# A change to a kernel

A Trainium2 kernel in raw Bass. Each change is traced through the code before it is run; then its result is given, and at the end why.

## The inputs

From the reference program:

~~~python
kernel_name = 'mk_hybrid_d1_jaxref_r8_4f3e2b'
~~~

The reference program's inputs, by name, type and shape:

~~~text
L0_attn_a_x: float32 [2, 1024, 128]
L0_attn_a_Wq1: float32 [128, 128]
L0_attn_a_Wq2: float32 [128, 128]
L0_attn_a_Wk1: float32 [128, 128]
L0_attn_a_Wk2: float32 [128, 128]
L0_attn_a_Wv: float32 [128, 256]
L0_attn_a_Wc: float32 [256, 128]
L0_attn_a_lq1: float32 [16, 8]
L0_attn_a_lk1: float32 [16, 8]
L0_attn_a_lq2: float32 [16, 8]
L0_attn_a_lk2: float32 [16, 8]
L0_attn_b_Wq: float32 [128, 1024]
L0_attn_b_Wk: float32 [128, 1024]
L0_attn_b_Wv: float32 [128, 1024]
L0_attn_b_Wo: float32 [1024, 128]
L0_attn_b_Wa: float32 [128, 16]
L0_attn_b_ba: float32 [16]
L0_ffn_router_w: float32 [8, 128]
L0_ffn_w_gate: float32 [8, 128, 512]
L0_ffn_w_up: float32 [8, 128, 512]
L0_ffn_w_down: float32 [8, 512, 128]
~~~

## The kernel

This version passes the check below. Parts that the changes do not touch are left out, as marked.

~~~python
import math
from contextlib import ExitStack
import concourse.bass as bass
from concourse import mybir
F32 = mybir.dt.float32
BF16 = mybir.dt.bfloat16
U32 = mybir.dt.uint32
ALU = mybir.AluOpType
ACT = mybir.ActivationFunctionType
AX = mybir.AxisListType
P = 128
LAMBDA_INIT = 0.8 - 0.6 * math.exp(-0.3 * (2 - 1))
# ... lines 13 to 18 left out
    def __init__(self, eng, sem, base=0):
        self.eng, self.sem, self.n, self.base = eng, sem, 0, base
    def link(self, ins):
        self.n += 1
        ins.then_inc(self.sem, 1)
        self.eng.wait_ge(self.sem, self.base + self.n)
def from_(t, lo):
    return not isinstance(t, int) or t >= lo
# ... lines 27 to 29 left out
def layer_norm(nc, tag, X, XN, XNT, ident, NT, x_loaded=None, on_pool=None, on_pe=None, on_sync=None,
               tp=None, on_dve=None):
    with ExitStack() as ctx:
# ... lines 33 to 45 left out
        block = ctx.enter_context(nc.Block())
        if on_pool is not None:
            @block.gpsimd
            def _(pool):
                on_pool()
        if on_sync is not None:
            @block.sync
            def _(sp):
                on_sync(sp)
        @block.vector
        def _(dve):
            chain = Chain(dve, dve_step)
            if on_dve is not None:
                on_dve()
            for t in range(NT):
                if x_loaded is not None and t % 4 == 0:
                    dve.wait_ge(x_loaded[t // 4], 16)
                last = nc.vector.bn_stats(stats[:, t, :], X[:, t, :])
            chain.link(last)
            for t in range(NT):
                last = nc.vector.bn_aggr(mv[:, t, :], stats[:, t, :])
            chain.link(last)
            nc.vector.tensor_scalar_add(ve[:], mv[:, :, 1], LN_EPS).then_inc(var_ready, 1)
            dve.wait_ge(sd_ready, 1)
            chain.link(nc.vector.reciprocal(rstd[:], sd[:]))
            for t in range(NT):
                nc.vector.tensor_scalar(XN[:, t, :], X[:, t, :], mv[:, t, 0:1], rstd[:, t:t + 1],
                                        ALU.subtract, ALU.mult).then_inc(xn_ready, 1)
        @block.scalar
        def _(act):
            act.wait_ge(var_ready, 1)
            nc.scalar.activation(sd[:], ve[:], ACT.Sqrt).then_inc(sd_ready, 1)
            for q in range(NT // 4):
                act.wait_ge(tp_ready, q + 1)
                nc.scalar.activation(XNT[:, q * 512:(q + 1) * 512], tp[:, q % 2, :], ACT.Copy).then_inc(tp_free, 1)
        @block.tensor
        def _(pe):
            for t in range(NT):
                q = t // 4
                if t % 4 == 0 and q >= 2:
                    pe.wait_ge(tp_free, q - 1)
                pe.wait_ge(xn_ready, t + 1)
                last = nc.tensor.transpose(tp[:, q % 2, (t % 4) * P:(t % 4 + 1) * P], XN[:, t, :], ident[:])
                if t % 4 == 3:
                    last.then_inc(tp_ready, 1)
                if on_pe is not None and t % 4 == 3 and q:
                    pe.wait_ge(tp_free, q)
                    for j in range(4 * q - 4, 4 * q):
                        on_pe(j)
            if on_pe is not None:
                pe.wait_ge(tp_free, NT // 4)
                for j in range(NT - 4, NT):
                    on_pe(j)
def diff_attention(nc, X, W3, ident, identb, io, scratch, load_next):
    NB, NTOK, D, H, HS = 2, 1024, 128, 16, 8
    NT = NB * NTOK // P
    KB = NTOK // P
    G = NB * H // 2
    U = 4
    VW = 32
# ... lines 106 to 111 left out
    with ExitStack() as ctx:
        def sb(name, shape, dt=F32):
            return ctx.enter_context(nc.sbuf_tensor(name, shape, dt))
        def sem(name):
            return nc.alloc_semaphore(name)
# ... lines 117 to 138 left out
        with ExitStack() as c2:
            XNT = c2.enter_context(nc.sbuf_tensor("a_XNT", [P, NT * P], F32))
# ... lines 141 to 143 left out
            WV = c2.enter_context(nc.sbuf_tensor("a_WV", [P, 2 * P], F32))
            LQ = c2.enter_context(nc.sbuf_tensor("a_LQ", [P, 4, H, HS], F32))
# ... lines 146 to 156 left out
            with ExitStack() as c3:
                XN = c3.enter_context(nc.sbuf_tensor("a_XN", [P, NT, D], F32))
                vpad = nc.alloc_semaphore("a_vpad")
                rows_set = nc.alloc_semaphore("a_rows_set")
# ... lines 161 to 170 left out
                def fill_rows():
                    nc.gpsimd.memset(maskb[:], 0.0).then_inc(mask_zero, 1)
                    nc.gpsimd.wait_ge(mask_zero, 1)
                    nc.gpsimd.affine_select(out=maskb[:], in_=maskb[:], compare_op=ALU.is_ge, fill=NEG, base=0,
                                            pattern=[[0, 4], [-1, P]], channel_multiplier=1).then_inc(rows_set, 1)
# ... lines 176 to 189 left out
            with nc.Block() as block:
                @block.tensor
                def _(pe):
                    pe.wait_ge(w_loaded, 16 * 9)
                    pe.wait_ge(w_turned, 1)
                    for n, (att, qk, b, c) in enumerate(items):
                        if n >= 3:
                            pe.wait_ge(rest_ready, n - 2)
                        nc.tensor.matmul(pp[:, n % 3, :], WP[:, 2 * att + qk, :],
                                         XNT[:, b * NTOK + c * 512:b * NTOK + c * 512 + 512],
                                         start=True, stop=True).then_inc(qk_ready, 1)
                        t = n
                        if t >= 2:
                            pe.wait_ge(v_free, t - 1)
                        nc.tensor.matmul(pv[:, t % 2, 0:2 * P], XNT[:, t * P:(t + 1) * P], WV[:],
                                         start=True, stop=True).then_inc(v_ready, 1)
                @block.scalar
                def _(act):
                    act.wait_ge(lsum_ready, 1)
                    nc.scalar.activation(le[:], ls[:], ACT.Exp).then_inc(lexp_ready, 1)
                    for n in range(len(items) + 1):
                        if n < len(items):
                            act.wait_ge(qk_ready, n + 1)
                            nc.scalar.activation(part_of(n, 0), pp[:, n % 3, :], ACT.Copy).then_inc(p0_ready, 1)
                        if n:
                            act.wait_ge(rest_ready, n)
                            nc.scalar.activation(part_of(n - 1, 1), rest[:, (n - 1) % 3, :], ACT.Copy)\
                              .then_inc(p1_ready, 1)
# ... lines 218 to 244 left out
                def _(pool):
                    for n in range(len(items)):
                        pool.wait_ge(p1_ready, n + 1)
                        nc.gpsimd.tensor_tensor(part_of(n, 2), rest[:, n % 3, :], part_of(n, 1),
                                                ALU.subtract).then_inc(p2_ready, 1)
                @block.sync
                def _(sp):
                    sp.wait_ge(rows_set, 1)
                    for dst, src in ((identx, identb), (maskx, maskb)):
                        for base in HALF:
                            sp.dma_start(dst[64 - base:128 - base], src[base:base + 64]).then_inc(turned_over, 16)
                    for n, (att, qk, b, c) in enumerate(items):
                        if c == 0:
                            continue
                        sp.wait_ge(p2_ready, n + 1)
                        for part in range(3):
                            dst = QK[qk, part, :, b * 8:(b + 1) * 8, :, att, :]
                            sp.dma_start(dst.rearrange("d g h n -> d (g h) n"), parts[:, n // 2, part])\
                              .then_inc(parts_stored[b], 16)
                        if n == len(items) // 2 + 3:
                            sp.wait_ge(parts_stored[0], NSTORED)
                            load_operands(sp, 0, 0)
        with ExitStack() as c2:
# ... lines 268 to 279 left out
            s2_done, exp_done, mask_done, pv_done, pv_free = map(
# ... lines 281 to 324 left out
            with nc.Block() as block:
                @block.sync
                def _(sp):
                    sp.wait_ge(const_s, 1)
                    def m_store(g):
                        sp.wait_ge(s1_free, slot_of["turn", g, 0] + 1)
                        for a, base in enumerate(HALF):
                            for t in range(2):
                                sp.dma_start(QS[base + KR + t:base + KR + t + 1, g % NQ]
                                             .rearrange("o h (k q) -> o (h k) q", q=P),
                                             mrow[2 * KB * a:2 * KB * (a + 1), t]).then_inc(m_rows, 16)
                    load_operands(sp, 1, 1)
                    load_operands(sp, 2, 2)
                    sp.wait_ge(parts_stored[1], NSTORED)
                    m_store(0)
                    for g in range(1, G):
                        m_store(g)
                        if g + 2 < G:
                            sp.wait_ge(s2_done, g * N2 * U)
                            load_operands(sp, g + 2, (g + 2) % NQ)
                @block.tensor
                def _(pe):
                    def max_slot(n):
                        kind, g, i = slots[n]
# ... lines 349 to 351 left out
                        if kind == "turn":
                            pe.wait_ge(m_part, g + 1)
                            nc.tensor.transpose(S1[0:U * KB, b, 0, 0:P], mxc[:], ident[:]).then_inc(s1_done, 1)
# ... lines 355 to 383 left out
                    def score_pair(g, i, h):
                        s, pieces = g % NQ, t2[i]
                        for a, base in enumerate(HALF):
                            j = (g * N2 + i) * U + 2 * h + a
                            if j >= 3:
                                pe.wait_ge(exp_done, j - 2)
# ... lines 390 to 394 left out
                    def value_step(g, n, part):
# ... lines 396 to 409 left out
                        if part == 0:
# ... lines 411 to 415 left out
                            pe.wait_ge(exp_done, (g * N2 + step + 1) * U)
# ... lines 417 to 448 left out
                def _(act):
                    for b in range(NB):
                        act.wait_ge(parts_stored[b], NSTORED)
                    def sums_out(g, c):
                        act.wait_ge(pv_done, g * N2 + (N2 if c else END0 + 1))
                        nc.scalar.activation(OT[:, g, c * 512:(c + 1) * 512], PV[:], ACT.Copy).then_inc(pv_free, 1)
                    for n in range(G * N2):
                        g, i = divmod(n, N2)
                        for u in range(U):
# ... lines 458 to 461 left out
                            nc.scalar.activation(PB[:, j % NPB, :], S2[:, j % 3, :], ACT.Exp, scale=SC).then_inc(exp_done, 1)
# ... lines 463 to 468 left out
                def _(pool):
                    for g in range(G):
                        for i, k in masked:
                            n = g * N2 + i
                            pool.wait_ge(exp_done, (n + 1) * U)
                            first, col = n * U % NPB, t2[i][k][3]
                            tri = PB[:, first:first + U, col:col + P]
                            nc.gpsimd.affine_select(out=tri, in_=tri, compare_op=ALU.is_ge, fill=0.0, base=0,
                                                    pattern=[[0, U], [1, P]], channel_multiplier=-1).then_inc(mask_done, 1)
# ... lines 478 to 522 left out
        with ExitStack() as c2:
            def sb2(name, shape, dt=F32):
                return c2.enter_context(nc.sbuf_tensor(name, shape, dt))
# ... lines 526 to 534 left out
            TP = c2.enter_context(nc.psum_tensor("TP", [P, 16, 2, 2, 32], F32))
# ... lines 536 to 543 left out
            with nc.Block() as block:
                @block.sync
                def _(sp):
                    sp.dma_start(WC[:], io["Wc"].rearrange("(k p) n -> p k n", p=P)).then_inc(wc_loaded, 16)
                    load_next(sp)
# ... lines 549 to 582 left out
                def _(act):
                    for k in range(NP + 4):
                        _, p1, p2, _, p4, _ = stages(k)
                        if p2 is not None:
                            act.wait_ge(var_ready, p2 + 1)
                            nc.scalar.activation(sd[:, p2 % NB2], var[:, p2 % NB2], ACT.Sqrt).then_inc(sd_ready, 1)
                        if p4 is not None:
                            act.wait_ge(yt_done, p4 + 1)
                            nc.scalar.activation(ynT[:], YT[:], ACT.Copy).then_inc(ynt_ready, 1)
                        if p1 is not None:
                            act.wait_ge(yc_ready, p1 + 1)
                            nc.scalar.activation(sq[:, p1 % NB2], yc[:, p1 % NB2], ACT.Square).then_inc(sq_ready, 1)
                @block.gpsimd
                def _(pool):
                    def over_values(ap):
                        return ap.unsqueeze(3).to_broadcast([P, 16, 2, 16])
                    for k in range(NP + 3):
# ... lines 600 to 612 left out
                        if p0 is not None:
                            b = p0 % NB2
                            pool.wait_ge(tp_free, 2 * p0 + 2)
                            nc.gpsimd.tensor_tensor(y1[:, b], y1[:, b], y2[:, b], ALU.subtract).then_inc(y_ready, 1)
# ... lines 617 to 657 left out
class Router:
    E, TOPK, FF = 8, 2, 512
    NT = 16
    SLOTS = NT * TOPK + E - 1
def load_experts(nc, sp, W3, RW, io, loaded):
    E, FF = Router.E, Router.FF
# ... lines 664 to 671 left out
def moe(nc, tag, X, W3, RW, ident, io, scratch, experts_loaded, prefetch, store=None):
    E, FF, NT, SLOTS = Router.E, Router.FF, Router.NT, Router.SLOTS
    FK = FF // P
    NTOK, ROWS = NT * P, 2 * NT * P
# ... lines 676 to 681 left out
    with ExitStack() as ctx:
        def sb(name, shape, dt=F32):
            return ctx.enter_context(nc.sbuf_tensor(f"{tag}_{name}", shape, dt))
        def ps(name, shape):
            return ctx.enter_context(nc.psum_tensor(f"{tag}_{name}", shape, F32))
# ... lines 687 to 690 left out
        XN, XNT = sb("XN", [P, NT, P]), sb("XNT", [P, NT * P])
# ... lines 692 to 701 left out
        tiles, ends, base = (sb(k, [P, E]) for k in ("tiles", "ends", "base"))
# ... lines 703 to 713 left out
        XT, YP, LB = (ps(k, [P, 512]) for k in ("XT", "YP", "LB"))
# ... lines 715 to 736 left out
        with nc.Block() as block:
            @block.sync
            def _(sp):
                for q in range(NQ):
                    sp.wait_ge(xn_ready, TQ * q + TQ)
                    sp.dma_start(XD[q * TQ * P:(q + 1) * TQ * P, :].rearrange("(t p) d -> p t d", p=P), XN[:, quarter(q), :])\
                      .then_inc(xn_stored, 16)
                prefetch(sp)
                results_in(sp, 0)
                if store is not None:
                    for q in range(NQ):
                        sp.wait_ge(summed, q + 1)
                        store(sp, q)
            @block.gpsimd
            def _(pool):
# ... lines 752 to 763 left out
                nc.gpsimd.affine_select(out=tri[:], in_=tri[:], compare_op=ALU.is_gt, fill=0.0, base=0,
                                        pattern=[[1, P]], channel_multiplier=-1).then_inc(const_r, 1)
# ... lines 766 to 789 left out
            def _(pe):
# ... lines 791 to 834 left out
                def x_turn(s):
# ... lines 836 to 838 left out
                    nc.tensor.transpose(XT[:, 0:P], xs[:, s % XB], ident[:]).then_inc(xt_done, 1)
# ... lines 840 to 868 left out
            def _(act):
# ... lines 870 to 872 left out
                def turned_copy(q):
                    act.wait_ge(tp_done, q + 1)
                    nc.scalar.activation(XNT[:, q * 512:(q + 1) * 512], GP[:, q % 2, :], ACT.Copy).then_inc(tp_copied, 1)
# ... lines 876 to 884 left out
                nc.scalar.activation(far_exp[:], far[:], ACT.Exp).then_inc(far_exp_ready, 1)
                def x_copy(s):
                    act.wait_ge(xt_done, s + 1)
                    nc.scalar.activation(xt[:, s % 2], XT[:, 0:P], ACT.Copy).then_inc(xt_copied, 1)
# ... lines 889 to 917 left out
            def _(dve):
# ... lines 919 to 927 left out
                def normalise(q):
                    dve.wait_ge(sd_ready, q + 1)
                    chain.link(nc.vector.reciprocal(rstd[:, quarter(q)], sd[:, quarter(q)]))
                    for t in range(TQ * q, TQ * q + TQ):
                        nc.vector.tensor_scalar(XN[:, t, :], X[:, t, :], mv[:, t, 0:1], rstd[:, t:t + 1],
                                                ALU.subtract, ALU.mult).then_inc(xn_ready, 1)
# ... lines 934 to 960 left out
                nc.vector.tensor_tensor(far[:], top[:, :, 1], top[:, :, 0], ALU.subtract).then_inc(far_ready, 1)
# ... lines 962 to 984 left out
                nc.vector.tensor_scalar(marks[:, :, 1], marks[:, :, 2], iop[:, 0:1], None, ALU.mult).then_inc(marked, 1)
# ... lines 986 to 992 left out
                nc.vector.tensor_scalar(source[:], token[:], float(P), 0.0, ALU.subtract, ALU.max).then_inc(sourced, 1)
# ... lines 994 to 1009 left out
                def gate(s):
                    dve.wait_ge(silu_done, s + 1)
                    dve.wait_ge(u_done, s + 1)
                    nc.vector.tensor_tensor(hs[:, s % 2], gs[:, s % 2], UP[:, s % 2], ALU.mult).then_inc(h_ready, 1)
# ... lines 1014 to 1023 left out
                for q in range(NQ):
                    dve.wait_ge(gathered[q][0], 16)
                    for t in range(TQ * q, TQ * q + TQ):
                        last = nc.vector.scalar_tensor_tensor(out=X[:, t, :], in0=GB[:, q, 0, t % TQ],
                                                              scalar=wts[:, 0, t:t + 1], in1=X[:, t, :], op0=ALU.mult,
                                                              op1=ALU.add)
                    last.then_inc(first_added, 1)
                    dve.wait_ge(weighted, TQ * q + TQ)
# ... lines 1032 to 1038 stand in the diff
    EPS, SHIFT = 1e-6, 2.0
    with ExitStack() as ctx:
        def sb(name, shape, dt=F32):
            return ctx.enter_context(nc.sbuf_tensor("d_" + name, shape, dt))
        def sem(name):
            return nc.alloc_semaphore("d_" + name)
        XNT = sb("XNT", [P, NT * P])
# ... lines 1046 to 1117 stand in the diff
            ins = nc.tensor.matmul(ZP[:, t * H:(t + 1) * H], XNT[:, t * P:(t + 1) * P], WA[:], start=True, stop=True)
            if t == NT - 1:
                ins.then_inc(z_done, 1)
# ... lines 1121 to 1126 stand in the diff
                    nc.tensor.matmul(PA[:, bank, :], xc[:, b], W[:, c * 512:(c + 1) * 512], start=True, stop=True)\
                      .then_inc(proj_done, 1)
                def keys(n, b):
                    pe.wait_ge(xc_ready, n + 1)
                    for c in range(2):
                        if from_(n, 1):
                            pe.wait_ge(elu_done, n * 4 + (c - 1))
                        project_natural(b, c, WK, c)
                def values(n, b, c):
                    pe.wait_ge(elu_done, n * 4 + (c + 1))
                    project_natural(b, c, WV, c)
# ... lines 1138 to 1144 left out
                def keys_turn(n, b, c):
                    if c:
                        pe.wait_ge(kt_copied, n * 2 + 1)
                    else:
# ... lines 1149 to 1151 left out
                        elif n == 1:
                            pe.wait_ge(kt_copied, 2)
# ... lines 1154 to 1157 left out
                def outputs_turn(t, c):
                    if c:
                        pe.wait_ge(yt_copied, t * 2 + 1)
                    else:
                        pe.wait_ge(yn_done, t + 1)
                        pe.wait_ge(kt_copied, t * 2 + 4 if not isinstance(t, int) or t < NT - 1 else 2 * NT)
                    for j in range(4):
                        hp = 4 * c + j
                        last = nc.tensor.transpose(TR[:, j], YN[:, hp * P:(hp + 1) * P], ident[:])
                    last.then_inc(yt_done, 1)
                def project_out(t, half_updates):
                    pe.wait_ge(yt_copied, t * 2 + 2)
                    pe.wait_ge(supd_done, half_updates)
# ... lines 1171 to 1194 stand in the diff
                        pe.wait_ge(comb_done, t * 4 + i)
                    if from_(t, 1) and i % 2 == 0:
                        pe.wait_ge(supd_done, t * 2 + (i // 2 - 1))
                    for j in range(2):
                        hp = 2 * i + j
                        last = nc.tensor.matmul(OX[:, 2 * j * VW:2 * (j + 1) * VW], QT[:, b, hp, :],
                                                S[:, hp].rearrange("p h v -> p (h v)"), start=True, stop=True)
                    last.then_inc(inter_done, 1)
                def within_chunk(t, b, i):
# ... lines 1204 to 1210 stand in the diff
                    if c == 0:
                        pe.wait_ge(ks_done, t + 1)
                        if from_(t, 1):
                            pe.wait_ge(supd_done, t * 2)
                    elif from_(t, 1):
# ... lines 1216 to 1218 left out
                    for j in range(4):
                        for h in range(2):
                            hh = 2 * (4 * c + j) + h
                            last = nc.tensor.matmul(SU[64 * h:64 * h + 64, j * VW:(j + 1) * VW],
                                                    KS[:, b, hh * DH:(hh + 1) * DH], V1[:, b, hh, :],
# ... lines 1224 to 1233 stand in the diff
                        scores(t, b, i + 1)
                    elif not last:
                        scores(t + 1, 1 - b, 0)
# ... lines 1237 to 1258 left out
                        project_out(t - 1, t * 2 + 1)
                keys(0, 0)
                pe.wait_ge(la_ready, 1)
                laf = la[:].rearrange("p t h -> p (t h)")
                nc.tensor.matmul(LP[:, 0:NT * H], triu[:], laf, start=True, stop=True)
                nc.tensor.matmul(TP[:, 0:NT * H], ones[:], laf, start=True, stop=True).then_inc(l_done, 1)
                for c in range(2):
                    values(0, 0, c)
# ... lines 1267 to 1283 stand in the diff
                over_pairs(pe, 2, NT - 1, step)
                step(NT - 1, (NT - 1) % 2, last=True)
                for c in range(2):
# ... lines 1287 to 1289 left out
            @block.scalar
            def _(act):
                def exp_(n, k, j):
# ... lines 1293 to 1301 stand in the diff
                        act.wait_ge(intra_done, (n - 1) * 4)
                        act.wait_ge(su_done, (n - 1) * 2)
                    nc.scalar.activation(V1[:, b, 8 * c:8 * c + 8, 0:DH], PA[:, c].rearrange("p (h v) -> p h v", v=DH),
                                         ACT.Copy).then_inc(v_done, 1)
                def kt_copy(n, b, c):
# ... lines 1307 to 1330 stand in the diff
                    n, nb = t + 1, 1 - b
                    exp_decay(t, b, 1)
                    if not last:
# ... lines 1334 to 1348 left out
                nc.scalar.activation(ez[:], mz[:], ACT.Exp).then_inc(ez_ready, 1)
                act.wait_ge(ez1_ready, 1)
                nc.scalar.activation(lz[:], ez[:], ACT.Ln).then_inc(lz_ready, 1)
# ... lines 1352 to 1355 left out
                act.wait_ge(l_ready, 1)
                nc.scalar.activation(eL[:], L[:], ACT.Exp).then_inc(e_ready, 1)
                act.wait_ge(rem_ready, 1)
                nc.scalar.activation(wk[:], rem[:], ACT.Exp).then_inc(e_ready, 1)
                tp = TP[:, 0:NT * H].rearrange("p (t k h) -> p t k h", t=NT, h=2)
                for h in range(2):
                    q = slice(64 * h, 64 * h + 64)
                    nc.scalar.activation(dec[q], tp[q, :, :, h], ACT.Exp).then_inc(e_ready, 1)
# ... lines 1364 to 1374 stand in the diff
                over_pairs(act, 2, NT - 1, step)
                step(NT - 1, (NT - 1) % 2, last=True)
                yt_copy(NT - 1, 0)
                yt_copy(NT - 1, 1)
            @block.gpsimd
            def _(pool):
# ... lines 1381 to 1394 stand in the diff
                    if from_(t, 2):
                        pool.wait_ge(su_done, (t - 1) * 2)
                    nc.gpsimd.tensor_tensor(KS[:, b].rearrange("p (h v) -> p h v", v=DH),
                                            Kn[:, b].rearrange("p (h v) -> p h v", v=DH),
                                            wk[:, bass.ds(t, 1), :].rearrange("p o h -> p (o h)").unsqueeze(2)
                                            .to_broadcast([P, H, DH]), ALU.mult).then_inc(ks_done, 1)
                def state_decayed(t, c):
                    if from_(t, 1):
                        pool.wait_ge(supd_done, t * 2 + (c - 1))
                    q = slice(4 * c, 4 * c + 4)
                    nc.gpsimd.tensor_tensor(SD[:, q].rearrange("p k h v -> p k (h v)"),
                                            S[:, q].rearrange("p k h v -> p k (h v)"),
                                            dec[:, bass.ds(t, 1), q].rearrange("p o h -> p (o h)").unsqueeze(2)
                                            .to_broadcast([P, 4, 2 * VW]), ALU.mult).then_inc(sd_done, 1)
                def divide(t, b):
# ... lines 1410 to 1412 left out
                    nc.gpsimd.tensor_tensor(YN[:].rearrange("p (h v) -> p h v", v=DH), O[:, b, :, 0:DH],
                                            rd[:].unsqueeze(2).to_broadcast([P, H, DH]), ALU.mult).then_inc(yn_done, 1)
                def step(t, b, last=False, copy=True):
# ... lines 1416 to 1426 left out
                    if copy:
                        x_copy(t + 2, b)
                    if not last:
# ... lines 1430 to 1438 stand in the diff
                mask(0, 0)
                step(0, 0)
                step(1, 1)
# ... lines 1442 to 1445 left out
            @block.vector
            def _(dve):
                def elu(n, k, j, dst):
                    dve.wait_ge(exp_done, n * 4 + (k + 1))
                    nc.vector.scalar_tensor_tensor(out=dst, in0=PA[:, j % 2], scalar=0.0, in1=etmp[:, k], op0=ALU.max,
                                                   op1=ALU.add).then_inc(elu_done, 1)
                def elu_keys(n, b):
                    if from_(n, 2):
# ... lines 1454 to 1457 left out
                def elu_queries(n, b):
                    if from_(n, 2):
                        dve.wait_ge(inter_done, (n - 1) * 4)
                    for c in range(2):
                        elu(n, 2 + c, 4 + c, QT[:, b, 4 * c:4 * c + 4].rearrange("p k q -> p (k q)"))
                def weigh(t, i):
                    dve.wait_ge(masked, t * 4 + (i + 1))
# ... lines 1465 to 1471 stand in the diff
                        dve.wait_ge(yn_done, t - 1)
                    nc.vector.tensor_tensor(ox[:], OX[:, 0:4 * VW].rearrange("p (h v) -> p h v", v=VW),
                                            eL[:, bass.ds(t, 1), 4 * i:4 * i + 4].rearrange("p o h -> p (o h)")
                                            .unsqueeze(2).to_broadcast([P, 4, VW]), ALU.mult).then_inc(ox_ready, 1)
                    dve.wait_ge(ox_ready, t * 4 + (i + 1))
                    nc.vector.tensor_tensor(O[:, b, 4 * i:4 * i + 4].rearrange("p h v -> p (h v)"), OI[:, 0:4 * VW],
                                            ox[:].rearrange("p h v -> p (h v)"), ALU.add).then_inc(comb_done, 1)
                def reciprocals(t, b):
                    dve.wait_ge(comb_done, t * 4 + 4)
                    if from_(t, 1):
                        dve.wait_ge(yn_done, t)
                    nc.vector.tensor_scalar_add(rd[:], O[:, b, :, DH], EPS).then_inc(rd_step, 1)
                    dve.wait_ge(rd_step, t + 1)
                    nc.vector.reciprocal(rd[:], rd[:]).then_inc(rd_ready, 1)
                def update(t, c):
                    dve.wait_ge(su_done, t * 2 + (c + 1))
                    dve.wait_ge(sd_done, t * 2 + (c + 1))
                    dve.wait_ge(inter_done, t * 4 + (2 * c + 2))
# ... lines 1490 to 1495 left out
                def add_out(t):
                    dve.wait_ge(wo_done, t + 1)
                    xs = X[:, bass.ds(t, 1), :].rearrange("p o d -> p (o d)")
                    nc.vector.tensor_tensor(xs, xs, SU[:, 0:D], ALU.add).then_inc(x_added, 1)
# ... lines 1500 to 1522 left out
                zp = ZP[:, 0:NT * H].rearrange("p (t h) -> p t h", h=H)
                chain.link(nc.vector.tensor_tensor(zz[:], zp, ba[:].unsqueeze(1).to_broadcast([P, NT, H]), ALU.add))
                chain.link(nc.vector.tensor_scalar_add(zz[:], zz[:], SHIFT))
                nc.vector.scalar_tensor_tensor(out=mz[:], in0=zz[:], scalar=-1.0, in1=zz[:], op0=ALU.mult,
                                               op1=ALU.min).then_inc(mz_ready, 1)
                dve.wait_ge(ez_ready, 1)
                nc.vector.tensor_scalar_add(ez[:], ez[:], 1.0).then_inc(ez1_ready, 1)
                dve.wait_ge(lz_ready, 1)
                nc.vector.scalar_tensor_tensor(out=la[:], in0=zz[:], scalar=0.0, in1=lz[:], op0=ALU.min,
# ... lines 1532 to 1546 stand in the diff
                    nc.vector.memset(dec[:, t, :], 0.0).then_inc(cut_ready, 1)
                dve.wait_ge(cut_ready, 4)
# ... lines 1549 to 1555 left out
def program(nc, io, out, upto="all"):
    NT = 16
    with ExitStack() as ctx:
        X = ctx.enter_context(nc.sbuf_tensor("X", [P, NT, P], F32))
        W3 = ctx.enter_context(nc.sbuf_tensor("W3", [P, 3 * Router.E * Router.FF], F32))
        RW = ctx.enter_context(nc.sbuf_tensor("RW", [P, Router.E], F32))
        experts_loaded = ctx.enter_context(nc.semaphore("experts_loaded"))
        ident = ctx.enter_context(nc.sbuf_tensor("ident", [P, P], F32))
# ... lines 1564 to 1570 stand in the diff
            @block.gpsimd
            def _(pool):
                nc.gpsimd.memset(ident[:], 0.0).then_inc(ident_zero, 1)
                nc.gpsimd.memset(identb[:], 0.0).then_inc(ident_zero, 1)
                pool.wait_ge(ident_zero, 2)
                for m in (ident, identb):
                    nc.gpsimd.affine_select(out=m[:], in_=m[:], compare_op=ALU.not_equal, fill=1.0, base=0,
                                            pattern=[[-1, P]], channel_multiplier=1).then_inc(ident_zero, 1)
# ... lines 1579 to 1584 left out
        HDH = 16 * 64
        between = ctx.enter_context(ExitStack())
        WQ, WK, WV = (between.enter_context(nc.sbuf_tensor("d_" + n, [P, HDH], F32)) for n in ("WQ", "WK", "WV"))
        WO = between.enter_context(nc.sbuf_tensor("d_WO", [P, HDH // P, P], F32))
        WA, ba = (between.enter_context(nc.sbuf_tensor("d_" + n, [P, 16], F32)) for n in ("WA", "ba"))
        d_loaded = ctx.enter_context(nc.semaphore("d_loaded"))
        def load_decay_weights(sp):
            for w, n in ((WA, "Wa"), (WK, "Wk"), (WV, "Wv"), (WQ, "Wq")):
                sp.dma_start(w[:], d[n]).then_inc(d_loaded, 16)
            sp.dma_start(ba[:], d["ba"].partition_broadcast(P)).then_inc(d_loaded, 16)
            sp.dma_start(WO[:], d["Wo"].rearrange("(k p) d -> p k d", p=P)).then_inc(d_loaded, 16)
        if upto != "attn_a":
            with nc.cleanup_on_exit():
# ... lines 1598 to 1604 stand in the diff
              .then_inc(out_stored, 16)
        if upto == "all":
            with nc.cleanup_on_exit():
                moe(nc, "m2", X, W3, RW, ident, f, scratch, experts_loaded, lambda sp: None, store_out)
        with nc.Block() as block:
            @block.sync
            def _(sp):
                sp.wait_ge(out_stored, 16 * 4)
# ... lines 1613 to 1630 left out
~~~

## The check

Each version is built for the chip and then run in the instruction-level simulator with its race detector on. The run must end, and the outputs must be finite and agree with the reference within bounds. A version can fail by a data race, a semaphore race, a deadlock, NaN or inf, wrong values, a read of memory that it has not written, or a refusal by the build. The simulator fills memory that was never written with NaN and refuses most reads of bytes that still belong to an earlier tile. The race detector takes semaphore waits and drains, with what follows from them, as order. Queue order serves between TensorE's matmuls and transposes, except in the row-tile case below; on another engine it does not order a compute instruction's write after an earlier compute instruction's read, whatever the distance. It also counts as data races, when nothing orders them, two engines on one PSUM bank and 32-partition quadrant, reads included; two matmuls from different row tiles of one tiling mode into one bank and quadrant; and two Pool instructions in which different Q7 cores both read or both write the same 16 partitions, the cores being counted from each operand's start partition. A wait on an engine's compute instruction covers its earlier compute instructions. Most reads of SBUF or PSUM bytes last written under another tensor's name are refused, padding included.

## Change 1, to the kernel above

~~~diff
--- before.py
+++ after.py
@@ -1032,7 +1032,7 @@
                     dve.wait_ge(first_added, q + 1)
                     nc.vector.tensor_tensor(X[:, quarter(q), :], X[:, quarter(q), :], GB[:, q, 1], ALU.add)\
                       .then_inc(summed, 1)
-def decay_attention(nc, X, ident, identb, weights):
+def decay_attention(nc, X, ident, weights, LR):
     NT, CPS, D, H, DH = 16, 8, 128, 16, 64
     HP, HG = H // 2, 4
     VW = DH + 1
@@ -1046,72 +1046,57 @@
         WQ, WK, WV, WO, WA, ba, wb_loaded = weights
         triu = sb("triu", [P, P])
         gate_d = sb("gate", [P, 4])
-        LT = sb("LT", [P, NT, P], BF16)
-        pick = sb("pick", [P, H, P], BF16)
-        pick1 = sb("pick1", [P, H])
+        LTS = sb("LTS", [P, 2, P])
+        LQ = sb("LQ", [P, 2, H, P])
         ones = sb("ones", [P, P])
-        la, L, nL, eL, wk, rem = (sb(n, [P, NT, H]) for n in ("la", "L", "nL", "eL", "wk", "rem"))
+        la, L, nL, eL, wk = (sb(n, [P, NT, H]) for n in ("la", "L", "nL", "eL", "wk"))
         dec = sb("dec", [P, NT, HP])
         S = sb("S", [P, HP, 2, VW])
         V1 = sb("V1", [P, 2, H, VW])
-        zz, mz, ez, lz = (sb(n, [P, NT, H]) for n in ("zz", "mz", "ez", "lz"))
-        Lp = sb("Lp", [P, NT, 3, H], BF16)
-        Lr = sb("Lr", [P, NT, H])
         xc = sb("xc", [P, 2, P])
-        nlc = sb("nlc", [P, 2, H])
         etmp = sb("etmp", [P, 4, 512])
-        enegs = sb("enegs", [P, 4, 512])
+        enegs = sb("enegs", [P, 2, 512])
         Kn = sb("Kn", [P, 2, H * DH])
         QT = sb("QT", [P, 2, HP, P])
-        KTZ = sb("KTZ", [P, 2, HP, 2, P])
+        KT = sb("KT", [P, 2, HP, P])
         KS = sb("KS", [P, 2, H * DH])
         SD = sb("SD", [P, HP, 2, VW])
-        DM = sb("DM", [P, 2, 4, P])
-        WB = sb("WB", [P, 2, 4, P])
+        DM = sb("DM", [P, 4, 2, 2, P])
+        WB = sb("WB", [P, 2, 2, 2, P])
         ox = sb("ox", [P, 4, VW])
         O = sb("O", [P, 2, H, VW])
+        zz, mz, ez, lz, rem = (O[:].rearrange("p b h v -> p (b h v)")[:, m * NT * H:(m + 1) * NT * H]
+                               .rearrange("p (t h) -> p t h", h=H) for m in range(5))
         rd = sb("rd", [P, H])
         YN = sb("YN", [P, H * DH])
         YTS = sb("YTS", [P, HP, P])
         def psum(name, shape):
             return ctx.enter_context(nc.psum_tensor("d_" + name, shape, F32))
-        PA, AT, LB = psum("PA", [P, 2, 512]), psum("AT", [P, 4, P]), psum("LB", [P, 4, P])
+        PA, AT = psum("PA", [P, 2, 512]), psum("AT", [P, 2, 512])
         OI, OX = psum("OI", [P, 512]), psum("OX", [P, 512])
         TR, SU = psum("TR", [P, 4, P]), psum("SU", [P, 512])
         names = ("xc_ready", "proj_done", "elu_done", "v_done", "exp_done", "yt_done", "yt_copied", "kt_done",
-                 "kt_copied", "lb_done", "at_done", "expd_done", "neg_done", "w_done", "inter_done", "intra_done",
+                 "kt_copied", "at_done", "expd_done", "neg_done", "w_done", "inter_done", "intra_done",
                  "ox_ready", "comb_done", "rd_step", "rd_ready", "yn_done", "wo_done", "x_added", "su_done", "ks_done",
                  "sd_done", "supd_done", "masked")
         (xc_ready, proj_done, elu_done, v_done, exp_done, yt_done, yt_copied, kt_done,
-         kt_copied, lb_done, at_done, expd_done, neg_done, w_done, inter_done, intra_done,
+         kt_copied, at_done, expd_done, neg_done, w_done, inter_done, intra_done,
          ox_ready, comb_done, rd_step, rd_ready, yn_done, wo_done, x_added, su_done, ks_done,
          sd_done, supd_done, masked) = map(sem, names)
-        ZP, LP, TP = LB[:].rearrange("p h n -> p (h n)"), OI, OX
-        LTP = (AT[0:3 * H].rearrange("p h n -> p (h n)"), SU[0:3 * H, :])
+        ZP, LP, TP, LTP = AT[:, 0], OI, OX, SU
+        lq_loaded = [sem(f"lq_loaded{b}") for b in range(2)]
         (const_d, z_done, step_d, mz_ready, ez_ready, ez1_ready, lz_ready, la_ready, l_done, rem_ready, l_ready, e_ready,
-         lp_ready, lt_done, lt_copied, nl_ready, nlc_ready, cut_ready) = map(
+         lt_done, lt_copied, lt_stored, nl_ready, cut_ready) = map(
             sem, ("const", "z_done", "step", "mz_ready", "ez_ready", "ez1_ready", "lz_ready", "la_ready", "l_done",
-                  "rem_ready", "l_ready", "e_ready", "lp_ready", "lt_done", "lt_copied", "nl_ready", "nlc_ready",
-                  "cut_ready"))
+                  "rem_ready", "l_ready", "e_ready", "lt_done", "lt_copied", "lt_stored", "nl_ready", "cut_ready"))
         def constants():
             nc.gpsimd.memset(ones[:], 1.0).then_inc(const_d, 1)
             nc.gpsimd.memset(triu[:], 1.0).then_inc(const_d, 1)
-            nc.gpsimd.memset(pick1[:], 0.0).then_inc(const_d, 1)
-            nc.gpsimd.wait_ge(const_d, 3)
+            nc.gpsimd.wait_ge(const_d, 2)
             nc.gpsimd.affine_select(out=triu[:], in_=triu[:], compare_op=ALU.is_ge, fill=0.0, base=0,
                                     pattern=[[1, P]], channel_multiplier=-1).then_inc(const_d, 1)
-            for part in range(3):
-                if part:
-                    nc.gpsimd.wait_ge(const_d, 4 + part)
-                nc.gpsimd.affine_select(out=pick1[:], in_=pick1[:], compare_op=ALU.not_equal, fill=1.0,
-                                        base=-H * part, pattern=[[-1, H]],
-                                        channel_multiplier=1).then_inc(const_d, 1)
-            nc.gpsimd.wait_ge(const_d, 7)
-            nc.gpsimd.tensor_copy(pick[:], pick1[:].unsqueeze(2).to_broadcast([P, H, P])).then_inc(const_d, 1)
-            nc.gpsimd.memset(LT[:].bitcast(U32), 0).then_inc(const_d, 1)
+            nc.gpsimd.memset(V1[:, :, :, DH:VW], 1.0).then_inc(const_d, 1)
             nc.gpsimd.memset(S[:], 0.0).then_inc(const_d, 1)
-            nc.gpsimd.memset(V1[:], 1.0).then_inc(const_d, 1)
-            nc.gpsimd.memset(KTZ[:], 0.0).then_inc(const_d, 1)
         def decay_logits(t):
             if t == 0:
                 nc.tensor.wait_ge(wb_loaded, 16 * 6)
@@ -1121,6 +1106,16 @@
         XN = etmp[:].rearrange("p k (t d) -> p (k t) d", d=P)
         layer_norm(nc, "d_ln", X, XN, XNT, ident, NT, None, constants, decay_logits, None, PA)
         with nc.Block() as block:
+            @block.sync
+            def _(sp):
+                sp.wait_ge(lt_copied, 1)
+                sp.dma_start(LR.rearrange("(g t) h n -> (t h) g n", g=2), LTS[:]).then_inc(lt_stored, 16)
+                sp.wait_ge(lt_stored, 16)
+                for t in range(NT):
+                    if t >= 2:
+                        sp.wait_ge(expd_done, (t - 1) * 4)
+                    sp.dma_start(LQ[:, t % 2].rearrange("p h n -> p (h n)"),
+                                 LR[t].rearrange("h n -> (h n)").partition_broadcast(P)).then_inc(lq_loaded[t % 2], 16)
             @block.tensor
             def _(pe):
                 def project_natural(b, bank, W, c):
@@ -1171,24 +1166,17 @@
                     for hp in range(HP):
                         last = nc.tensor.matmul(SU[:, 0:D], YTS[:, hp], WO[:, hp], start=(hp == 0), stop=(hp == HP - 1))
                     last.then_inc(wo_done, 1)
-                def decays(t, b, i):
-                    if i or from_(t, 1):
-                        pe.wait_ge(expd_done, t * 4 + i)
-                    for j in range(4):
-                        last = nc.tensor.matmul(LB[:, j], pick[:, 4 * i + j],
-                                                LT[:, bass.ds(t, 1), :].rearrange("p o n -> p (o n)"),
-                                                start=True, stop=True)
-                    last.then_inc(lb_done, 1)
                 def scores(t, b, i):
                     if i or from_(t, 1):
                         pe.wait_ge(w_done, t * 4 + i)
                     if i % 2 == 0:
                         pe.wait_ge(kt_copied, t * 2 + (1 + i // 2))
                         pe.wait_ge(elu_done, t * 4 + (3 + i // 2))
-                    for j in range(4):
-                        h = 4 * i + j
-                        last = nc.tensor.matmul(AT[:, j], KTZ[:, b, h // 2, h % 2, :], QT[:, b, h // 2, :],
-                                                start=True, stop=True)
+                    for r in range(2):
+                        for a in range(2):
+                            q = slice(64 * a, 64 * a + 64)
+                            last = nc.tensor.matmul(AT[:, a, r * P:(r + 1) * P], KT[q, b, 2 * i + r], QT[q, b, 2 * i + r],
+                                                    start=True, stop=True)
                     last.then_inc(at_done, 1)
                 def across_chunks(t, b, i):
                     if i or from_(t, 1):
@@ -1204,7 +1192,7 @@
                     pe.wait_ge(w_done, t * 4 + (i + 1))
                     for j in range(4):
                         h = 4 * i + j
-                        last = nc.tensor.matmul(OI[:, j * VW:(j + 1) * VW], WB[:, i % 2, j, :], V1[:, b, h, :],
+                        last = nc.tensor.matmul(OI[:, j * VW:(j + 1) * VW], WB[:, i % 2, j % 2, j // 2], V1[:, b, h, :],
                                                 start=True, stop=True)
                     last.then_inc(intra_done, 1)
                 def state(t, b, c):
@@ -1224,10 +1212,6 @@
                                                     start=True, stop=True)
                     last.then_inc(su_done, 1)
                 def slot(t, b, i, last=False):
-                    if i < 3:
-                        decays(t, b, i + 1)
-                    elif not last:
-                        decays(t + 1, 1 - b, 0)
                     across_chunks(t, b, i)
                     within_chunk(t, b, i)
                     if i < 3:
@@ -1267,17 +1251,11 @@
                 for c in range(2):
                     keys_turn(0, 0, c)
                     queries(0, 0, c)
-                pe.wait_ge(lp_ready, 1)
-                for q in range(NT // 4):
-                    if q >= 2:
-                        pe.wait_ge(lt_copied, q - 1)
-                    for j in range(4):
-                        last = nc.tensor.matmul(LTP[q % 2][:, j * P:(j + 1) * P],
-                                                Lp[:, 4 * q + j].rearrange("p a h -> p (a h)"), identb[:],
-                                                start=True, stop=True)
-                    last.then_inc(lt_done, 1)
-                pe.wait_ge(lt_copied, NT // 4)
-                decays(0, 0, 0)
+                pe.wait_ge(l_ready, 1)
+                for g in range(2):
+                    last = nc.tensor.transpose(LTP[:, g * P:(g + 1) * P],
+                                               L[:, 8 * g:8 * g + 8].rearrange("p t h -> p (t h)"), ident[:])
+                last.then_inc(lt_done, 1)
                 scores(0, 0, 0)
                 step(0, 0)
                 step(1, 1)
@@ -1293,9 +1271,11 @@
                     act.wait_ge(proj_done, n * 6 + (j + 1))
                     if from_(n, 1):
                         act.wait_ge(elu_done, n * 4 + (k - 3))
-                    nc.scalar.activation(enegs[:, k], PA[:, j % 2], ACT.Relu, scale=-1.0).then_inc(neg_done, 1)
+                    if n * 4 + k >= 2:
+                        act.wait_ge(exp_done, n * 4 + k - 1)
+                    nc.scalar.activation(enegs[:, k % 2], PA[:, j % 2], ACT.Relu, scale=-1.0).then_inc(neg_done, 1)
                     act.wait_ge(neg_done, n * 4 + (k + 1))
-                    nc.scalar.activation(etmp[:, k], enegs[:, k], ACT.Exp, scale=-1.0).then_inc(exp_done, 1)
+                    nc.scalar.activation(etmp[:, k], enegs[:, k % 2], ACT.Exp, scale=-1.0).then_inc(exp_done, 1)
                 def v_copy(n, b, c):
                     act.wait_ge(proj_done, n * 6 + (3 + c))
                     if from_(n, 2):
@@ -1307,24 +1287,20 @@
                     act.wait_ge(kt_done, n * 2 + (c + 1))
                     if from_(n, 2):
                         act.wait_ge(at_done, (n - 1) * 4)
-                    for h in range(2):
-                        q = slice(64 * h, 64 * h + 64)
-                        last = nc.scalar.activation(KTZ[q, b, 4 * c:4 * c + 4, h, :], TR[q], ACT.Copy)
-                    last.then_inc(kt_copied, 1)
+                    nc.scalar.activation(KT[:, b, 4 * c:4 * c + 4], TR[:], ACT.Copy).then_inc(kt_copied, 1)
                 def yt_copy(t, c):
                     act.wait_ge(yt_done, t * 2 + (c + 1))
                     if from_(t, 1):
                         act.wait_ge(wo_done, t)
                     nc.scalar.activation(YTS[:, 4 * c:4 * c + 4], TR[:], ACT.Copy).then_inc(yt_copied, 1)
                 def exp_decay(t, b, i):
-                    act.wait_ge(lb_done, t * 4 + (i + 1))
                     if i == 0:
-                        act.wait_ge(xc_ready, t + 1)
-                    if i >= 2 or from_(t, 1):
-                        act.wait_ge(w_done, t * 4 + (i - 1))
+                        act.wait_ge(lq_loaded[b], 16 * (t // 2 + 1))
+                    if from_(t, 1):
+                        act.wait_ge(w_done, (t - 1) * 4 + (i + 1))
                     for j in range(4):
                         h = 4 * i + j
-                        last = nc.scalar.activation(DM[:, i % 2, j], LB[:, j], ACT.Exp, bias=nlc[:, b, h:h + 1])
+                        last = nc.scalar.activation(DM[:, i, j % 2, j // 2], LQ[:, b, h], ACT.Exp, bias=nL[:, t, h:h + 1])
                     last.then_inc(expd_done, 1)
                 def step(t, b, last=False):
                     first = isinstance(t, int) and t == 0
@@ -1364,11 +1340,7 @@
                 for c in range(2):
                     kt_copy(0, 0, c)
                     exp_(0, 2 + c, 4 + c)
-                for q in range(NT // 4):
-                    act.wait_ge(lt_done, q + 1)
-                    nc.scalar.activation(LT[0:3 * H, 4 * q:4 * q + 4].rearrange("p t n -> p (t n)"), LTP[q % 2], ACT.Copy)\
-                      .then_inc(lt_copied, 1)
-                act.wait_ge(nlc_ready, 2)
+                act.wait_ge(nl_ready, 1)
                 exp_decay(0, 0, 0)
                 step(0, 0)
                 step(1, 1)
@@ -1381,14 +1353,13 @@
                 def x_copy(n, b):
                     if from_(n, 2):
                         pool.wait_ge(proj_done, (n - 1) * 6)
-                        pool.wait_ge(expd_done, (n - 1) * 4)
-                    nc.gpsimd.tensor_copy(xc[:, b], XNT[:, bass.ds(n * P, P)])
-                    nc.gpsimd.tensor_copy(nlc[:, b], nL[:, bass.ds(n, 1), :].rearrange("p o h -> p (o h)"))\
-                      .then_inc(xc_ready, 1)
+                    nc.gpsimd.tensor_copy(xc[:, b], XNT[:, bass.ds(n * P, P)]).then_inc(xc_ready, 1)
                 def mask(t, i):
                     pool.wait_ge(expd_done, t * 4 + (i + 1))
                     nc.gpsimd.tensor_tensor(gate_d[:, i:i + 1], ident[:, 0:1], ident[:, 0:1], ALU.add)
-                    nc.gpsimd.affine_select(out=DM[:, i % 2], in_=DM[:, i % 2], compare_op=ALU.is_ge, fill=0.0, base=0,
+                    nc.gpsimd.affine_select(out=DM[:, i].rearrange("p a r n -> p (a r) n"),
+                                            in_=DM[:, i].rearrange("p a r n -> p (a r) n"),
+                                            compare_op=ALU.is_ge, fill=0.0, base=0,
                                             pattern=[[0, 4], [1, P]], channel_multiplier=-1).then_inc(masked, 1)
                 def keys_decayed(t, b):
                     pool.wait_ge(elu_done, t * 4 + 2)
@@ -1430,9 +1401,6 @@
                         mask(t + 1, 0)
                 for n in range(2):
                     nc.gpsimd.tensor_copy(xc[:, n], XNT[:, n * P:(n + 1) * P]).then_inc(xc_ready, 1)
-                pool.wait_ge(nl_ready, 1)
-                for n in range(2):
-                    nc.gpsimd.tensor_copy(nlc[:, n], nL[:, n, :]).then_inc(nlc_ready, 1)
                 pool.wait_ge(cut_ready, 4)
                 state_decayed(0, 0)
                 keys_decayed(0, 0)
@@ -1465,7 +1433,8 @@
                     dve.wait_ge(at_done, t * 4 + (i + 1))
                     if i >= 2 or from_(t, 1):
                         dve.wait_ge(intra_done, t * 4 + (i - 1))
-                    nc.vector.tensor_tensor(WB[:, i % 2], AT[:], DM[:, i % 2], ALU.mult).then_inc(w_done, 1)
+                    nc.vector.tensor_tensor(WB[:, i % 2].rearrange("p a r n -> p a (r n)"), AT[:, :, 0:2 * P],
+                                            DM[:, i].rearrange("p a r n -> p a (r n)"), ALU.mult).then_inc(w_done, 1)
                 def combine(t, b, i):
                     dve.wait_ge(intra_done, t * 4 + (i + 1))
                     if i == 0 and from_(t, 2):
@@ -1532,15 +1501,13 @@
                                                op1=ALU.subtract).then_inc(la_ready, 1)
                 dve.wait_ge(l_done, 1)
                 nc.vector.tensor_copy(L[:].rearrange("p t h -> p (t h)"), LP[:, 0:NT * H]).then_inc(l_ready, 1)
+                dve.wait_ge(lt_done, 1)
+                nc.vector.tensor_copy(LTS[:].rearrange("p g n -> p (g n)"), LTP[:, 0:2 * P]).then_inc(lt_copied, 1)
                 dve.wait_ge(l_ready, 1)
                 nc.vector.tensor_tensor(rem[:].rearrange("p t h -> p (t h)"), TP[:, 0:NT * H],
                                         L[:].rearrange("p t h -> p (t h)"), ALU.subtract).then_inc(rem_ready, 1)
                 nc.vector.tensor_scalar_mul(nL[:], L[:], -1.0).then_inc(nl_ready, 1)
                 elu_keys(0, 0)
-                chain.link(nc.vector.tensor_copy(Lp[:, :, 0], L[:]))
-                chain.link(nc.vector.tensor_tensor(Lr[:], L[:], Lp[:, :, 0], ALU.subtract))
-                chain.link(nc.vector.tensor_copy(Lp[:, :, 1], Lr[:]))
-                nc.vector.tensor_tensor(Lp[:, :, 2], Lr[:], Lp[:, :, 1], ALU.subtract).then_inc(lp_ready, 1)
                 dve.wait_ge(e_ready, 4)
                 for t in range(0, NT, CPS):
                     nc.vector.memset(eL[:, t, :], 0.0).then_inc(cut_ready, 1)
@@ -1564,7 +1531,8 @@
         identb = ctx.enter_context(nc.sbuf_tensor("identb", [P, P], BF16))
         ident_zero = ctx.enter_context(nc.semaphore("ident_zero"))
         out_stored = ctx.enter_context(nc.semaphore("out_stored"))
-        scratch = {"qk": nc.dram_tensor("qk_parts", [2, 3, 8, 16, 2, 2, 1024], BF16, kind="Internal"),
+        scratch = {"lr": nc.dram_tensor("l_rows", [NT, 16, P], F32, kind="Internal"),
+                   "qk": nc.dram_tensor("qk_parts", [2, 3, 8, 16, 2, 2, 1024], BF16, kind="Internal"),
                    "xn": nc.dram_tensor("xn_rows", [NT * P, P], F32, kind="Internal"),
                    "yd": nc.dram_tensor("yd_rows", [2 * NT * P + Router.SLOTS * P, P], F32, kind="Internal")}
         with nc.Block() as block:
@@ -1598,7 +1566,7 @@
                 moe(nc, "m1", X, W3, RW, ident, f, scratch, experts_loaded, load_decay_weights)
         if upto not in ("attn_a", "ffn1"):
             with nc.cleanup_on_exit():
-                decay_attention(nc, X, ident, identb, (WQ, WK, WV, WO, WA, ba, d_loaded))
+                decay_attention(nc, X, ident, (WQ, WK, WV, WO, WA, ba, d_loaded), scratch["lr"])
         between.close()
         def store_out(sp, q):
             sp.dma_start(out.rearrange("b (t p) d -> p (b t) d", p=P)[:, 4 * q:4 * q + 4, :], X[:, 4 * q:4 * q + 4, :])\
~~~

### Trace

1. Hunks, in order.
 - Signature: `decay_attention` loses `identb` and gains `LR`.
 - Allocations: `LT`, `pick`, `pick1`, `Lp`, `Lr`, `nlc`, `KTZ` go. `LTS`, `LQ`, `KT` come. `DM` becomes four slots, `enegs` two. `zz, mz, ez, lz, rem` become views of `O`.
 - PSUM: `AT` takes two banks, `LB` goes, `ZP` is `AT[:, 0]`, `LTP` is `SU`.
 - Semaphores: `lb_done`, `lp_ready`, `nlc_ready` go; `lq_loaded`, `lt_stored` come. `constants()` shrinks.
 - New sync program: `LTS` to `LR`, then `LQ` broadcasts per chunk.
 - PE: `decays` goes, `scores` uses 64-row operands, `within_chunk` reindexes `WB`, and the prologue transposes `L` into `LTP`.
 - ACT: `enegs[:, k % 2]` with a wait, one `kt_copy`, `exp_decay` reads `LQ` with bias `nL`, and the `LT` copies go.
 - Pool: no `nlc` copies; `mask` works on `DM[:, i]`.
 - DVE: `weigh` reads both `AT` banks; a `lt_done` wait and the `LTS` copy come in; the `Lp` chain goes.
 - `program`: `scratch["lr"]` and the call.

2. Space. Per partition, `LTS` 1024, `LQ` 16384 and `DM` +4096 bytes add 21504. `LT` 4096, `pick` 4096, `KTZ` to `KT` 8192, `enegs` 4096 and five [16,16] tensors at 5120 already remove more, so SBUF shrinks. PSUM is PA 2, AT 2, OI, OX, TR, SU: eight banks of the eight in the core. Five views of 256 elements end at 1280, inside the 2080 of `O`.

3. Do the 64-row matmuls collide? `AT[:, a, r * P:(r + 1) * P]` puts a=0 in bank 0 and a=1 in bank 1, and `q` starts at partition 64a in both operands. Each row tile keeps its own bank, so the conflict that the Trainium skill's PSUM page describes for different row tiles in one bank does not arise. Head h = 4i + 2r + a has j = 2r + a, and `WB[:, i % 2, j % 2, j // 2]` is [a, r]; `DM[:, i, j % 2, j // 2]` agrees. `weigh` reads two runs of 256 from `AT[:, :, 0:2 * P]`, one tensor input in PSUM, which is legal.

4. `constants()`: the memsets of `ones` and `triu` give 2, and the wait is for 2 before the select of `triu`. The `V1` column DH and `S` are still set; columns 0 to 63 of `V1` come from `v_copy`. The count is consistent on the printed lines.

5. `L` rows. Group g transposes L[:, 8g:8g+8], 128 columns in (t h) order, so partition t*16+h of `LTS[:, g]` holds row (8g+t, h). The store to `"(g t) h n -> (t h) g n"` matches, and `sp.wait_ge(lt_stored, 16)` stands before any load from `LR`. The load of `LQ` slot t % 2 for t=2 waits `expd_done` 4, all of chunk 0; for t=15 it waits 56, through chunk 13. On the reader, chunk 2 waits `lq_loaded[0]` 32 and chunk 15 waits `lq_loaded[1]` 128. Each slot has its own semaphore, so two loads in flight cannot fill one count.

6. Who orders the read of `LTP` against the first `state` matmul into the same bank `SU`? `state(0, 0, 0)` waits `ks_done` 1; Pool reaches `keys_decayed(0, 0)` after `pool.wait_ge(cut_ready, 4)`; `cut_ready` is raised by DVE after the `LTS` copy. That order is closed, if the engines arrive there at all.

7. So do they arrive? DVE, in printed order: it copies `LP` to `L` and raises `l_ready`; then
 `dve.wait_ge(lt_done, 1)`, the `LTS` copy, `dve.wait_ge(l_ready, 1)`, `rem`, `nL`, and only then `elu_keys(0, 0)`.
 `elu_done` is incremented only in `elu`, on DVE, and the first call for chunk 0 is that `elu_keys(0, 0)`.

8. PE, in printed order: `keys(0, 0)` projects both halves with no `elu_done` wait, since `from_(0, 1)` is false. It waits `la_ready`, issues `LP` and `TP`, and raises `l_done`. Next is `values(0, 0, c)`, whose first line is `pe.wait_ge(elu_done, n * 4 + (c + 1))`: for n=0, c=0 the value is 1. After both values come `keys_turn(0, 0, c)` and `queries(0, 0, c)`, then `pe.wait_ge(l_ready, 1)`, the two transposes, and `last.then_inc(lt_done, 1)`.

9. Values at that point: `l_done` 1, `l_ready` 1, `elu_done` 0, `lt_done` 0. PE stands at `elu_done` >= 1 in `values(0, 0, 0)`. DVE stands at `lt_done` >= 1, ahead of `elu_keys(0, 0)`. Each waits for an instruction behind the other's wait. Could another engine raise either one? `lt_done` has its sole increment on the PE transpose; the ACT `exp_` only raises `neg_done` and `exp_done`. Might omitted lines 1500-1522 hold an earlier `elu`? A second chunk-0 call would upset the exact `elu_done` targets that the passing version uses, and the printed `elu_keys(0, 0)` already supplies chunk 0's first two. In the old order nothing on DVE ahead of `elu_keys(0, 0)` depended on `lt_done`; `l_done` precedes `values` on PE. The circle is new.

10. The other engines follow. ACT stops at `rem_ready`, since `rem` comes after DVE's wait, or earlier on PE's products. SP stops at `lt_copied` 1. Pool stops at `cut_ready` 4.

11. Remaining places. `enegs[:, k % 2]` waits `exp_done` n*4+k-1, the exp of two back (k=2, n=0: 1), which frees the slot. `DM[:, i]` at t>=1 waits `w_done` (t-1)*4+i+1, the `weigh` that read it. The `O` views are finished before `combine`: `rem` is read by ACT before its `e_ready`, and DVE waits `e_ready` 4. Whether `over_pairs` passes plain integers, which `n * 4 + k >= 2` and `nL[:, t, ...]` would prefer, lies in omitted lines 27 to 29.

12. Weighing: no race or unwritten read was found before the stop, and the operands are legal on the printed lines. The PE/DVE circle holds on every schedule, since both engines' waits are in program order. The forecast is a hang in the prologue of `decay_attention`, with PE at `elu_done` and DVE at `lt_done`.

Verdict before the run: it deadlocks (chance of passing: 3 in 100).

### Result

The version deadlocked.

~~~text
DeadlockException: Deadlock detected!
simulate(): machine quiescent with 68 timeline(s) still parked — deadlock:
  core 0 I-12774: parked on SemWait { wait: SyncWait { sync_type: semaphore, id: 146, ant_name: Some("d_lt_copied"), wait_mode: sem_ge_imm, wait_value: Some(1), wait_reg: None }, receive_overhead_ns: 0 }
  core 0 I-12815: parked on SemWait { wait: SyncWait { sync_type: semaphore, id: 106, ant_name: Some("d_elu_done"), wait_mode: sem_ge_imm, wait_value: Some(1), wait_reg: None }, receive_overhead_ns: 29 }
  core 0 I-14861: parked on SemWait { wait: SyncWait { sync_type: semaphore, id: 105, ant_name: Some("d_proj_done"), wait_mode: sem_ge_imm, wait_value: Some(3), wait_reg: None }, receive_overhead_ns: 8 }
[cut]
~~~

## Trying a fix

Steps 7 to 9 found it: the message parks a timeline at `d_elu_done` 1, and `d_lt_copied` 1 is never raised. The `lt_done` wait and `LTS` copy must follow `elu_keys(0, 0)`, and can still precede the `cut_ready` increments that protect `SU`. The message is cut.

~~~diff
--- before.py
+++ after.py
@@ -1502,6 +1502,4 @@
                 dve.wait_ge(l_done, 1)
                 nc.vector.tensor_copy(L[:].rearrange("p t h -> p (t h)"), LP[:, 0:NT * H]).then_inc(l_ready, 1)
-                dve.wait_ge(lt_done, 1)
-                nc.vector.tensor_copy(LTS[:].rearrange("p g n -> p (g n)"), LTP[:, 0:2 * P]).then_inc(lt_copied, 1)
                 dve.wait_ge(l_ready, 1)
                 nc.vector.tensor_tensor(rem[:].rearrange("p t h -> p (t h)"), TP[:, 0:NT * H],
@@ -1509,4 +1507,6 @@
                 nc.vector.tensor_scalar_mul(nL[:], L[:], -1.0).then_inc(nl_ready, 1)
                 elu_keys(0, 0)
+                dve.wait_ge(lt_done, 1)
+                nc.vector.tensor_copy(LTS[:].rearrange("p g n -> p (g n)"), LTP[:, 0:2 * P]).then_inc(lt_copied, 1)
                 dve.wait_ge(e_ready, 4)
                 for t in range(0, NT, CPS):
~~~

`elu_keys(0, 0)` now raises `elu_done` before DVE waits for `lt_done`, so PE can pass `values` and reach the transposes. ACT gets `rem_ready` beforehand and can serve `kt_copied`. The copy still precedes `cut_ready`, hence the first `state` write to `SU`. The remaining risk is a wait in the left-out body of `queries`, or a race in the later chunks that the hang hid; the printed counts there agree. Chance of passing: 85 in 100.

The patched version passed the check.

The run confirms that moving the `LTS` copy ends the hang; the patched version was not run on a chip. It is a cure and keeps all that the change set out to do: DVE's `lt_done` wait already stood ahead of the `cut_ready` memsets in change 1, and only its place against the `l_ready` wait, `rem`, `nL` and `elu_keys(0, 0)` moves. "must follow `elu_keys(0, 0)`" is too strong: PE's `l_ready` wait and transposes could move ahead of `values` instead. The risk named in `queries` was a guess at left-out lines.

## Why change 1 failed

The rule comes from the code: each engine meets its waits in program order, so two engines that each wait for something behind the other's wait never move. Before the change ACT copied the turned L rows, and no DVE wait ahead of `elu_keys(0, 0)` needed them. A chip would hang too (not run), since the Trainium skill's page on debugging hangs names unsatisfiable semaphore waits as a cause.

The trace in hindsight. The trace's forecast was right, by the right cause; steps 7 to 9 decided it and hold. Recounted: 21504 bytes added; 25600 removed by the items listed; eight PSUM banks; `expd_done` 56 for t=15; `lq_loaded` 32 and 128.

Step 9 partly rested on left-out lines of DVE's prologue; the parked wait for a first `elu_done` settles that no earlier increment existed. Of step 10's two stops for ACT, the message fits "or earlier on PE's products" and not `rem_ready`. Step 11 left `over_pairs` open; the patched version keeps those lines, so it is no fault under the check. Steps 3 and 5 found no race, and the patched version bears them out in the simulator. Step 6's order survives the patch, because the copy still stands ahead of the `cut_ready` increments.

To carry over. When a change adds a wait to an engine's program, walk the producing engine's queue from its start to the matching increment, and check that no wait on that path needs something the first engine issues after its new wait.
